# A change to a kernel

A Trainium2 kernel in raw Bass. Each change is traced through the code before it is run; then its result is given, and at the end why.

## The inputs

From the reference program:

~~~python
kernel_name = 'mk_perceiver_d1_seqx_r2_eb7e4a'
~~~

The reference program's inputs, by name, type and shape:

~~~text
x: float32 [8, 64, 512]
ctx_1024: float32 [8, 1601, 512]
L0_xattn_Wq: float32 [512, 512]
L0_xattn_bq: float32 [512]
L0_xattn_Wkv: float32 [512, 1024]
L0_xattn_bkv: float32 [1024]
L0_xattn_Wproj: float32 [512, 512]
L0_xattn_bproj: float32 [512]
L0_attn_WQ: float32 [16, 512, 64]
L0_attn_WK: float32 [16, 512, 64]
L0_attn_WV_down: float32 [16, 512, 64]
L0_attn_WV_up: float32 [16, 64, 512]
L0_ffn_Wg: float32 [512, 8]
L0_ffn_bg: float32 [8]
L0_ffn_W1: float32 [8, 512, 2048]
L0_ffn_b1: float32 [8, 2048]
L0_ffn_W2: float32 [8, 2048, 512]
L0_ffn_b2: float32 [8, 512]
~~~

## The kernel

This version passes the check below. Parts that the changes do not touch are left out, as marked.

~~~python
import math
from contextlib import ExitStack
import concourse.bass as bass
from concourse import mybir
from concourse.alu_op_type import AluOpType as ALU
ACT = mybir.ActivationFunctionType
F32 = mybir.dt.float32
FR = mybir.dt.float32r
BF16 = mybir.dt.bfloat16
I32 = mybir.dt.int32
AX = mybir.AxisListType
def f32(ap):
    return ap.bitcast(F32)
def perceiver_kernel(nc, x_in, ctx_in, Wq, bq, Wkv, bkv, Wproj, bproj,
                     WQ, WK, WVd, WVu, Wg, bg, W1, b1, W2, b2, out):
    B, S, D = x_in.shape
    CK = ctx_in.shape[1]
    P = 128
    T = B * S
    TT = T // P
    KC = D // P
    NH = 16
    HD = D // NH
# ... lines 24 to 27 left out
    assert T == 512 and D == 512 and NT == 13 and 0 < TAIL < P
    CHUNK = [(0, 7), (7, 6)]
    SUBS = [[(0, 4), (4, 3)], [(7, 3), (10, 3)]]
# ... lines 31 to 34 left out
    PIECES = [sum(KC + n for _, n in subs) for subs in SUBS]
# ... lines 36 to 45 left out
    q_dram = [nc.dram_tensor(f"qd_{part}", [D, T], F32, kind="Internal").ap() for part in ("hi", "lo")]
    r_dram = nc.dram_tensor("chunk_factors", [2, 2, NP, T], F32, kind="Internal").ap()
    o_dram = nc.dram_tensor("o_heads", [2, NP, P, T], F32, kind="Internal").ap()
    with ExitStack() as whole:
        sems = {}
        def sem(name):
            if name not in sems:
                sems[name] = whole.enter_context(nc.semaphore(name))
            return sems[name]
# ... lines 55 to 75 left out
        EARLY, LATE, END = 512, 79520, 212640
        def norm_vector(dve, n, x, xn, tmp, tiles=range(TT), prepare=None, between=None):
            done = sem("ln_step")
            at = [7 * (n - 1)]
            def link(ins):
                at[0] += 1
                ins.then_inc(done, 1)
                dve.wait_ge(done, at[0])
            stats, mv, ve, root, rs = tmp
            g = slice(tiles[0], tiles[-1] + 1)
            for t in tiles:
                if prepare:
                    prepare(t)
                ins = nc.vector.bn_stats(stats[:, t, :], x[:, t, :])
            link(ins)
            for t in tiles:
                ins = nc.vector.bn_aggr(mv[:, t, :], stats[:, t, :])
            link(ins)
            nc.vector.tensor_scalar(ve[:, g], mv[:, g, 1], EPS, None, ALU.add).then_inc(sem("ln_var"), 1)
            if between:
                between()
            dve.wait_ge(sem("ln_root"), n)
            link(nc.vector.reciprocal(root[:, g], root[:, g]))
            link(nc.vector.tensor_tensor(rs[:, g], root[:, g], root[:, g], ALU.mult))
            link(nc.vector.tensor_tensor(rs[:, g], rs[:, g], ve[:, g], ALU.mult))
            link(nc.vector.tensor_scalar(rs[:, g], rs[:, g], -0.5, 1.5, ALU.mult, ALU.add))
            link(nc.vector.tensor_tensor(rs[:, g], rs[:, g], root[:, g], ALU.mult))
            for t in tiles:
                ins = nc.vector.tensor_scalar(xn[:, t, :], x[:, t, :], mv[:, t, 0:1], rs[:, t:t + 1],
                                              ALU.subtract, ALU.mult)
            ins.then_inc(sem("ln_done"), 1)
            assert at[0] == 7 * n
        def norm_scalar(act, n, tmp, tiles=range(TT)):
            g = slice(tiles[0], tiles[-1] + 1)
            act.wait_ge(sem("ln_var"), n)
            nc.scalar.activation(tmp[3][:, g], tmp[2][:, g], ACT.Sqrt).then_inc(sem("ln_root"), 1)
        def three(pe, out_ap, pairs):
            last = None
            for i, ((sh, sl), (mh, ml)) in enumerate(pairs):
# ... lines 115 to 126 left out
        Wkv_hi = late("Wkv_hi", [P, KC, 2 * D], FR)
        Wkv_lo = late("Wkv_lo", [P, KC, 2 * D], FR)
        Wkv_raw = sb(LATE + 4 * KC * 2 * D, "Wkv_raw", [P, KC, 2 * D])
        Ks0 = late("Ks0", [P, NP, WIDE[0]], FR)
        Vs0 = late("Vs0", [P, CHUNK[0][1], NP, P], FR)
        cT_hi, cT_lo = [None, None], [None, None]
        for s in (1, 0):
            cT_hi[s] = late(f"cT_hi{s}", [P, KC, (4 - s) * P], FR)
            cT_lo[s] = late(f"cT_lo{s}", [P, KC, (4 - s) * P], FR)
        raw = [late(f"raw{s}", [P, 4 - s, D]) for s in range(2)]
        prep = area(EARLY, 62016)
        x_tok = prep("x_tok", [P, TT, D])
        xT_hi = prep("xT_hi", [P, KC, T], FR)
        xT_lo = prep("xT_lo", [P, KC, T], FR)
        Wq_hi = prep("Wq_hi", [P, KC, D], FR)
        Wq_lo = prep("Wq_lo", [P, KC, D], FR)
        Wq_raw = sb(EARLY + 4 * 8192, "Wq_raw", [P, KC, D])
# ... lines 144 to 157 left out
        lnt1 = (early("st1", [P, TT, 6]), early("mv1", [P, TT, 2]), early("ve1", [P, TT]),
# ... lines 159 to 175 left out
        W2_hi = [sb(at, f"sW_hi{i}", [P, KC, HH * SD], FR) for i, at in enumerate(slot_at)]
        W2_lo = [sb(at + 8192, f"sW_lo{i}", [P, KC, HH * SD], FR) for i, at in enumerate(slot_at)]
        W2_raw = [sb(at + 8192, f"sW_raw{i}", [P, KC, HH * SD]) for i, at in enumerate(slot_at)]
        x_sum = sb(LATE + 32768, "x_sum", [P, TT, D])
        Wp_lo = sb(LATE + 40960, "Wp_lo", [P, KC, D], FR)
        Wp_raw = sb(LATE + 40960, "Wp_raw", [P, KC, D])
        Wp_hi = sb(LATE + 49152, "Wp_hi", [P, KC, D], FR)
# ... lines 183 to 195 left out
        zeros = small("zeros", [P, D])
# ... lines 197 to 202 left out
        bpr = sb(LATE + 116736, "bpr", [P, D])
        xn2 = sb(LATE + 102400, "xn2", [P, TT, D])
# ... lines 205 to 207 left out
        def sub_cols(c, s):
            t0, n = SUBS[c][s]
            valid = sum(tile_rows(t) for t in range(t0, t0 + n))
            return valid, valid + valid % 2
# ... lines 212 to 219 left out
        def first_kv_bank(n):
            return bank((3, 7, 2)[n % 3] if n < 7 else (3, 2)[n % 2])
# ... lines 222 to 237 left out
        def program(block):
# ... lines 239 to 248 left out
            def load_queries(sp, b, half):
                pairs = slice(4 * half, 4 * half + 4)
                for part, dst in enumerate((Qs_hi, Qs_lo)):
# ... lines 252 to 265 left out
            def _(sp):
                load_part(sp, 0, 0, 0)
                wkv = Wkv.rearrange("(k p) n -> p k n", p=P)
                for k in range(KC):
                    sp.dma_start(Wkv_raw[:, k, :], wkv[:, k, :]).then_inc(sem(f"wkv_in{k}"), 16)
                sp.dma_start(bkc[:, :], bkv[0:D].rearrange("(j r) -> r j", r=64), allow_slow_non_contiguous=True).then_inc(sem("bk_in"), 16)
                sp.dma_start(x_tok[:, :, :], x_rows).then_inc(sem("x_in"), 16)
                sp.dma_start(Wq_raw[:, :, :], Wq.rearrange("(k p) n -> p k n", p=P)).then_inc(sem("wq_in"), 16)
                sp.dma_start(bqc[:, :], bq.rearrange("(m p) -> p m", p=P), allow_slow_non_contiguous=True).then_inc(sem("bq_in"), 16)
                load_part(sp, 0, 0, 1)
                sp.wait_ge(sem("turned"), KC)
                load_part(sp, 0, 1, 0)
                sp.wait_ge(sem("turned"), 3 * KC)
# ... lines 279 to 288 left out
                    sp.wait_ge(sem("turned"), turns_before(b, 0))
                    load_part(sp, b + 1, 0, 0)
                    sp.wait_ge(sem("turned"), turns_before(b, 0) + turn_of_ctx(3) + 1)
                    load_part(sp, b + 1, 0, 1)
                    sp.wait_ge(sem("turned"), turns_before(b, 0) + turn_of_ctx(7) + 1)
# ... lines 294 to 297 left out
                    sp.wait_ge(sem("turned"), turns_before(b, 1) + turn_of_ctx(3) + 1)
# ... lines 299 to 301 left out
                    store_outputs(sp, b, 1)
                with sp.Fori(0, BE) as b:
                    units(b)
                sync_seam(sp)
                sync_heads(sp)
                sync_experts(sp)
            @block.gpsimd
            def _(pool):
                nc.gpsimd.memset(ident[:, :], 0.0).then_inc(sem("ident0"), 1)
                pool.wait_ge(sem("ident0"), 1)
                nc.gpsimd.affine_select(out=ident[:, :], in_=ident[:, :], compare_op=ALU.not_equal, fill=1.0,
                                        base=0, pattern=[[-1, P]], channel_multiplier=1) \
                    .then_inc(sem("ident_ready"), 1)
                nc.gpsimd.memset(f32(Qs_hi[:, :, :]), 0.0).then_inc(sem("q_zeroed"), 1)
                nc.gpsimd.memset(f32(Qs_lo[:, :, :]), 0.0).then_inc(sem("q_zeroed"), 1)
                nc.gpsimd.memset(factor[:, :], 0.0).then_inc(sem("f_zeroed"), 1)
                pool_seam(pool)
                pool_heads(pool)
                pool_experts(pool)
            @block.scalar
            def _(act):
                def ctx_hi(n, acc, c, s, k):
                    valid, _ = sub_cols(c, s)
                    act.wait_ge(sem("turned"), n + 1)
                    nc.scalar.copy(cT_hi[s][:, k, 0:valid], acc[:, 0:valid]) \
                        .then_inc(sem("turn_hi"), 1)
                def kv_hi(n, acc, c, piece):
                    kind, s, i = piece_of(c, piece)
                    t0, _ = SUBS[c][s]
                    o = (t0 - CHUNK[c][0]) * P
                    act.wait_ge(sem("kv_made"), n + 1)
                    if kind == "K":
                        _, wide = sub_cols(c, s)
                        for h in range(2):
                            ins = nc.scalar.activation(Ks[c][0:64, 2 * i + h, o:o + wide], acc[64 * h:64 * h + 64, 0:wide],
                                                       ACT.Identity, bias=bkc[:, 2 * i + h:2 * i + h + 1])
                    else:
                        M = tile_rows(t0 + i)
                        ins = nc.scalar.copy(Vs[c][0:M, t0 + i - CHUNK[c][0], :, 0:64],
                                             acc[0:M, :].rearrange("p (j r) -> p j r", r=64))
                    ins.then_inc(sem("kv_hi"), 1)
                def first_ctx_hi(n, c, s, k):
# ... lines 344 to 375 stand in the diff
                    act.wait_ge(sem("q_scaled"), m + 1)
                    nc.scalar.copy(q_hi[:, m, :], q_sb[:, m, :]).then_inc(sem("q_hi"), 1)
                for k in range(KC):
                    first_kv_hi(8 + k)
                    first_ctx_hi(3 * KC + k, 1, 0, k)
                for n in range(12, KV_FIRST):
                    first_kv_hi(n)
                act.wait_ge(sem("q_out"), 32)
                act.sem_inc(sem("p_exp"), 1)
                def unit(b, c, turn0, ctx, beside=None):
                    kv0, pair0 = kv_before(b, c), pairs_before(b, c)
                    first = slots_of(1 - c)
                    def probs_hi(i, q):
                        n = turn_of_probs(i, q, ctx)
                        acc = bank(P_BANKS[q])
                        tiles = prob_groups(c)[q]
                        full = [t for t in tiles if tile_rows(CHUNK[c][0] + t) == P]
                        act.wait_ge(sem("turned"), turn0 + n + 1)
                        ins = nc.scalar.copy(PT[:, full[0]:full[-1] + 1, 0, :],
                                             acc[:, 0:P * len(full)].rearrange("p (t r) -> p t r", r=P))
                        if len(full) < len(tiles):
                            ins = nc.scalar.copy(PT[0:TAIL, tiles[-1], 0, :],
                                                 acc[0:TAIL, P * len(full):P * len(tiles)])
                        ins.then_inc(sem("turn_hi"), 1)
                    for i in range(STEPS):
                        if i >= 1:
                            probs_hi(i, 0)
                            probs_hi(i, 1)
                        if i < NP:
                            act.wait_ge(sem("s_max"), pair0 + i + 1)
                            nc.scalar.activation(Pr[:, i % 2, 0:VALID[c]], S_cols(c, 0, VALID[c]), ACT.Exp,
                                                 bias=stat[:, 0, c, i:i + 1], accum_out=stat[:, 1, c, i:i + 1]) \
                                .then_inc(sem("p_exp"), 1)
                        if ctx:
                            for n in range(first[i], first[i + 1]):
                                kv_hi(kv0 + n, kv_bank(1 - c, n), 1 - c, n)
                                if n == first[i] and i < ctx:
                                    cc, s = (1 - c, 1) if i < KC else (c, 0)
                                    ctx_hi(turn0 + turn_of_ctx(i), bank(C_BANK), cc, s, i % KC)
                        if beside:
                            beside(i)
                with act.Fori(0, BE) as b:
                    unit(b, 0, turns_before(b, 0), 2 * KC)
                    unit(b, 1, turns_before(b, 1), 2 * KC)
                unit(BE, 0, turns_before(BE, 0), KC, beside=lambda i: scalar_factors(act, i))
                unit(BE, 1, turns_before(BE, 0) + LAST_TURNS, 0, beside=lambda i: scalar_beside(act, i))
                scalar_seam(act)
                scalar_heads(act)
                scalar_experts(act)
            @block.vector
            def _(dve):
                def ctx_lo(n, acc, c, s, k):
                    valid, _ = sub_cols(c, s)
                    dve.wait_ge(sem("turn_hi"), n + 1)
                    nc.vector.tensor_tensor(cT_lo[s][:, k, 0:valid], acc[:, 0:valid],
                                            f32(cT_hi[s][:, k, 0:valid]), ALU.subtract).then_inc(sem("turn_lo"), 1)
                def kv_lo(n, acc, c, piece):
                    kind, s, i = piece_of(c, piece)
                    t0, _ = SUBS[c][s]
                    o = (t0 - CHUNK[c][0]) * P
                    dve.wait_ge(sem("kv_hi"), n + 1)
                    if kind == "K":
                        _, wide = sub_cols(c, s)
                        for h in range(2):
                            j = 2 * i + h
                            ins = nc.vector.scalar_tensor_tensor(
                                out=Ks[c][64:128, j, o:o + wide], in0=acc[64 * h:64 * h + 64, 0:wide],
                                scalar=bkc[:, j:j + 1], in1=f32(Ks[c][0:64, j, o:o + wide]),
                                op0=ALU.add, op1=ALU.subtract)
                    else:
                        M, t = tile_rows(t0 + i), t0 + i - CHUNK[c][0]
                        ins = nc.vector.tensor_tensor(Vs[c][0:M, t, :, 64:128],
                                                      acc[0:M, :].rearrange("p (j r) -> p j r", r=64),
                                                      f32(Vs[c][0:M, t, :, 0:64]), ALU.subtract)
                    ins.then_inc(sem("kv_lo"), 1)
                def first_ctx_lo(n, c, s, k):
# ... lines 452 to 487 stand in the diff
                for m in range(KC):
                    dve.wait_ge(sem("q_made"), m + 1)
                    nc.vector.tensor_scalar(q_sb[:, m, :], bank(Q_BANKS[m]), bqc[:, m:m + 1], QK_SCALE,
                                            ALU.add, ALU.mult).then_inc(sem("q_scaled"), 1)
                for m in range(KC):
                    dve.wait_ge(sem("q_hi"), m + 1)
                    nc.vector.tensor_tensor(q_lo[:, m, :], q_sb[:, m, :], f32(q_hi[:, m, :]), ALU.subtract) \
                        .then_inc(sem("q_split"), 1)
                for k in range(KC):
                    first_kv_lo(8 + k)
                    first_ctx_lo(3 * KC + k, 1, 0, k)
                for n in range(12, KV_FIRST):
                    first_kv_lo(n)
                dve.wait_ge(sem("q_out"), 32)
                dve.sem_inc(sem("o_summed"), 1)
                def unit(b, c, turn0, ctx, beside=None):
                    kv0, pair0 = kv_before(b, c), pairs_before(b, c)
                    first = slots_of(1 - c)
                    def probs_lo(i, q):
                        n = turn_of_probs(i, q, ctx)
                        acc = bank(P_BANKS[q])
                        tiles = prob_groups(c)[q]
                        full = [t for t in tiles if tile_rows(CHUNK[c][0] + t) == P]
                        dve.wait_ge(sem("turn_hi"), turn0 + n + 1)
                        ins = nc.vector.tensor_tensor(PT[:, full[0]:full[-1] + 1, 1, :],
                                                      acc[:, 0:P * len(full)].rearrange("p (t r) -> p t r", r=P),
                                                      f32(PT[:, full[0]:full[-1] + 1, 0, :]), ALU.subtract)
                        if len(full) < len(tiles):
                            ins = nc.vector.tensor_tensor(PT[0:TAIL, tiles[-1], 1, :],
                                                          acc[0:TAIL, P * len(full):P * len(tiles)],
                                                          f32(PT[0:TAIL, tiles[-1], 0, :]), ALU.subtract)
                        ins.then_inc(sem("turn_lo"), 1)
                    for i in range(STEPS):
                        if i < NP:
                            dve.wait_ge(sem("s_made"), pair0 + i + 1)
                            nc.vector.tensor_reduce(stat[:, 0, c, i:i + 1], S_cols(c, 0, VALID[c]), AX.X, ALU.max,
                                                    negate=True).then_inc(sem("s_max"), 1)
                        if i >= 1:
                            probs_lo(i, 0)
                            probs_lo(i, 1)
                        if ctx:
                            for n in range(first[i], first[i + 1]):
# ... lines 530 to 556 left out
            def _(pe):
                def turn_ctx(n, acc, b, c, s, k):
                    t0, tiles = SUBS[c][s]
                    if k == 0:
                        pe.wait_ge(sem(f"raw_in{s}"), raw_count(b, c, s))
                    pe.wait_ge(sem("turn_lo"), n - 2)
                    for i in range(tiles):
                        M = tile_rows(t0 + i)
                        ins = nc.tensor.matmul(acc[:, i * P:i * P + M],
                                               raw[s][0:M, i, k * P:(k + 1) * P], ident[0:M, 0:M],
                                               is_transpose=True, start=True, stop=True)
                    ins.then_inc(sem("turned"), 1)
                def make_kv(acc, c, piece):
                    kind, s, i = piece_of(c, piece)
                    t0, _ = SUBS[c][s]
                    if kind == "K":
                        _, wide = sub_cols(c, s)
                        cols = slice(i * P, (i + 1) * P)
                        ins = three(pe, acc[:, 0:wide],
                                    [((Wkv_hi[:, k, cols], Wkv_lo[:, k, cols]),
                                      (cT_hi[s][:, k, 0:wide], cT_lo[s][:, k, 0:wide])) for k in range(KC)])
                    else:
                        M = tile_rows(t0 + i)
                        rows = slice(i * P, i * P + M)
                        ins = three(pe, acc[0:M, :],
                                    [((cT_hi[s][:, k, rows], cT_lo[s][:, k, rows]),
                                      (Wkv_hi[:, k, D:2 * D], Wkv_lo[:, k, D:2 * D])) for k in range(KC)])
                    ins.then_inc(sem("kv_made"), 1)
                pe.wait_ge(sem("ident_ready"), 1)
                pe.wait_ge(sem("raw_in0"), 16)
                for k in range(KC):
                    if k >= 3:
                        pe.wait_ge(sem("turn_lo"), k - 2)
                    for i in range(SUBS[0][0][1]):
                        ins = nc.tensor.matmul(first_turn_bank(k)[:, i * P:(i + 1) * P],
                                               raw[0][:, i, k * P:(k + 1) * P], ident[:, :],
                                               is_transpose=True, start=True, stop=True)
                    ins.then_inc(sem("turned"), 1)
                def first_turn_ctx(n, c, s, k):
                    turn_ctx(n, first_turn_bank(n), 0, c, s, k)
                def turn_x(k):
                    if k == 0:
                        pe.wait_ge(sem("ln_done"), 1)
                    pe.wait_ge(sem("turn_lo"), KC + k - 2)
                    for t in range(TT):
                        ins = nc.tensor.matmul(first_turn_bank(KC + k)[:, t * P:(t + 1) * P],
# ... lines 603 to 628 stand in the diff
                    three(pe, bank(Q_BANKS[m]), [((Wq_hi[:, k, cols], Wq_lo[:, k, cols]), (xT_hi[:, k, :], xT_lo[:, k, :]))
                                                 for k in range(KC)]).then_inc(sem("q_made"), 1)
                pe.wait_ge(sem("turn_lo"), 3 * KC)
                for n in range(8, KV_FIRST):
                    pe.wait_ge(sem("kv_lo"), n - 1)
                    make_kv(first_kv_bank(n), 0, n)
                    if n < 8 + KC:
                        first_turn_ctx(3 * KC + n - 8, 1, 0, n - 8)
                pe.wait_ge(sem("q_scaled"), KC)
                def unit(b, c, turn0, ctx, beside=None):
                    kv0, pair0 = kv_before(b, c), pairs_before(b, c)
                    first = slots_of(1 - c)
                    def scores(i):
                        pe.wait_ge(sem("p_exp"), pair0 + i + 1)
                        if i == 0:
                            pe.wait_ge(sem("kv_lo"), kv0 - SUBS[c][1][1])
                        if c == 0 and i % 4 == 0:
                            pe.wait_ge(sem(f"q_in{i // 4}"), b * 128 + 128)
                        for part, Q in enumerate((Qs_hi, Qs_lo)):
                            for k0, k1 in ((0, HALF[c]), (HALF[c], WIDE[c])):
                                ins = nc.tensor.matmul(S_cols(c, k0, k1), Q[:, i, :], Ks[c][:, i, k0:k1],
                                                       start=(part == 0), stop=(part == 1))
                        ins.then_inc(sem("s_made"), 1)
                    def turn_probs(i, q):
                        if q == 0:
                            pe.wait_ge(sem("p_exp"), pair0 + i + 1)
                        pe.wait_ge(sem("turn_lo"), turn0 + (q - 1 if i == 1 else turn_of_probs(i - 1, q, ctx) + 1))
                        tiles = prob_groups(c)[q]
                        for t in tiles:
                            M, at = tile_rows(CHUNK[c][0] + t), (t - tiles[0]) * P
                            ins = nc.tensor.matmul(bank(P_BANKS[q])[0:M, at:at + P],
                                                   Pr[:, (i - 1) % 2, t * P:t * P + M], ident[:, :],
                                                   is_transpose=True, start=True, stop=True)
                        ins.then_inc(sem("turned"), 1)
                    def outputs(i):
                        if i == 1:
                            pe.wait_ge(sem("kv_lo"), kv0)
                        pe.wait_ge(sem("turn_lo"), turn0 + turn_of_probs(i, 1, ctx) + 1)
                        pe.wait_ge(sem("o_summed"), pair0 + i)
                        for t in range(CHUNK[c][1]):
                            M = tile_rows(CHUNK[c][0] + t)
                            ins = nc.tensor.matmul(psO_heads, Vs[c][0:M, t, i - 1, :],
# ... lines 671 to 673 left out
                    for i in range(STEPS):
# ... lines 675 to 679 left out
                        if ctx:
                            for n in range(first[i], first[i + 1]):
                                pe.wait_ge(sem("kv_lo"), kv0 + (n if n == 5 and PIECES[1 - c] == 15 else n - 1))
                                if n in (0, KC + SUBS[1 - c][0][1]):
                                    pe.wait_ge(sem("turn_lo"), turn0 + (turn_of_ctx(KC - 1) + 1 if n else 0))
# ... lines 685 to 715 left out
        sorted_x = nc.dram_tensor("sorted_x", [ROWS * P, D], F32, kind="Internal").ap()
        sorted_out = nc.dram_tensor("sorted_out", [ROWS * P, D], F32, kind="Internal").ap()
# ... lines 718 to 742 left out
        FIRST, LAST = slice(0, T - P), slice(T - P, T)
        NEW = slice(OLD, T)
        spread_bank = bank(7).rearrange("p (c m t) -> p c m t", c=2, m=KC)
        def load_head_weights(sp, w):
            kind, half = UNITS2[w]
            heads = slice(HH * half, HH * half + HH)
            if kind == "U":
                rows = WVu[heads].rearrange("n d e -> (n d) e")
            for k in range(KC):
                if kind == "U":
                    ins = sp.dma_start(W2_raw[w % SLOTS2][:, k, :], rows[k * P:(k + 1) * P, :])
                else:
                    W = {"Q": WQ, "K": WK, "V": WVd}[kind]
                    ins = sp.dma_start(W2_raw[w % SLOTS2][:, k, :].rearrange("p (n d) -> p n d", d=SD),
                                       W[heads, k * P:(k + 1) * P, :].rearrange("n p d -> p n d"))
                ins.then_inc(sem(f"sw_in{w % SLOTS2}"), 16)
        def head_weights_hi(act, w):
            act.wait_ge(sem(f"sw_in{w % SLOTS2}"), 64 * (w // SLOTS2 + 1))
            nc.scalar.copy(W2_hi[w % SLOTS2][:, :, :], W2_raw[w % SLOTS2][:, :, :]).then_inc(sem("sw_hi"), 1)
        def sync_seam(sp):
# ... lines 763 to 776 left out
            sp.wait_ge(sem("turned"), turns_before(BE, 0) + turn_of_ctx(KC - 1) + 1)
            load_old_outputs(1)
            sp.wait_ge(sem("kv_made"), KV_LAST + KC + SUBS[1][0][1])
# ... lines 780 to 786 left out
            sp.wait_ge(sem("kv_made"), KV_LAST + PIECES[1])
# ... lines 788 to 795 left out
            sp.dma_start(bvc[:, :], bkv[D:2 * D].rearrange("(m p) -> p m", p=P),
# ... lines 797 to 805 left out
        def pool_seam(pool):
            pool.wait_ge(sem("kv_made"), KV_LAST + PIECES[1])
# ... lines 808 to 814 left out
            for h in range(2):
                rows = slice(64 * h, 64 * h + 64)
# ... lines 817 to 822 left out
                for jj in range(2):
                    cols = slice(64 * jj + HD * h, 64 * jj + HD * (h + 1))
                    nc.gpsimd.memset(spread7[rows, jj, cols], 1.0).then_inc(sem("masks_ready"), 1)
# ... lines 826 to 840 left out
        def scalar_factors(act, i):
# ... lines 842 to 844 left out
            elif i == 5:
                act.wait_ge(sem("f_made"), 1)
                nc.scalar.copy(factorT[:, :], bank(C_BANK)[:, 0:P]).then_inc(sem("f_turned"), 1)
# ... lines 848 to 852 left out
        def scalar_beside(act, i):
            if i == 3:
                act.wait_ge(sem("wp_in"), 16)
                nc.scalar.copy(Wp_hi[:, :, :], Wp_raw[:, :, :]).then_inc(sem("wp_hi"), 1)
            elif i in (4, 5):
                scalar_old_hi(act, 2 * (i - 4))
                scalar_old_hi(act, 2 * (i - 4) + 1)
            elif i == 6:
                head_weights_hi(act, 0)
            elif i == 7:
                act.wait_ge(sem("shifted7"), 1)
                nc.scalar.activation(part7[:, :, :], part7[:, :, :], ACT.Exp).then_inc(sem("exp7"), 1)
            elif i == 8:
                head_weights_hi(act, 1)
        def scalar_seam(act):
            act.wait_ge(sem("joined7"), 1)
            nc.scalar.copy(oT_hi[:, :, NEW], o7[:, 0, 1, :, :]).then_inc(sem("oT_hi"), 1)
            def turned_hi(k):
                act.wait_ge(sem("x2_turned"), k + 1)
                nc.scalar.copy(x2T_hi[:, k, FIRST], bank(X_BANKS[k])[:, FIRST]).then_inc(sem("x2_hi"), 1)
            norm_scalar(act, 2, lnt2, FIRST_TILES)
            turned_hi(0)
            turned_hi(1)
            norm_scalar(act, 3, lnt2, LAST_TILE)
# ... lines 877 to 879 left out
            nc.scalar.copy(x2T_hi[:, :, LAST], psS[:, :, LAST]).then_inc(sem("x2_hi"), 1)
        def vector_factors(dve, i):
            if i == 0:
# ... lines 883 to 885 left out
                nc.vector.tensor_tensor(part_f[:, :, :, :], top[:, :, :].unsqueeze(2).broadcast_to([P, BE, 2, NP]),
                                        stats[:, :, 0, :, :], ALU.subtract).then_inc(sem("f_shifted"), 1)
            elif i == 2:
# ... lines 889 to 902 left out
        def vector_old_lo(dve, m):
            dve.wait_ge(sem("oT_hi"), m + 1)
            nc.vector.scalar_tensor_tensor(out=oT_lo[:, m, 0:OLD], in0=oA[0][:, 0, m, :], scalar=bvc[:, m:m + 1],
                                           in1=f32(oT_hi[:, m, 0:OLD]), op0=ALU.add, op1=ALU.subtract) \
                .then_inc(sem("oT_lo"), 1)
        def vector_beside(dve, i):
            if i == 3:
                dve.wait_ge(sem("wp_hi"), 1)
                nc.vector.tensor_tensor(Wp_lo[:, :, :], Wp_raw[:, :, :], f32(Wp_hi[:, :, :]), ALU.subtract) \
                    .then_inc(sem("wp_lo"), 1)
            elif i in (4, 5):
                vector_old_lo(dve, 2 * (i - 4))
                vector_old_lo(dve, 2 * (i - 4) + 1)
            elif i == 6:
                dve.wait_ge(sem("x_again"), 16)
                dve.wait_ge(sem("bp_in"), 16)
                nc.vector.tensor_tensor(x_sum[:, :, :], x_sum[:, :, :],
                                        bpr[:, :].unsqueeze(1).broadcast_to([P, TT, D]), ALU.add) \
                    .then_inc(sem("x_base"), 1)
            elif i == 7:
# ... lines 923 to 926 left out
                nc.vector.tensor_tensor(part7[:, :, :], top7[:, :].unsqueeze(1).broadcast_to([P, 2, NP]),
                                        stat[:, 0, :, :], ALU.subtract).then_inc(sem("shifted7"), 1)
        def vector_seam(dve):
# ... lines 930 to 964 left out
            nc.vector.tensor_tensor(oT_lo[:, :, NEW], o7[:, 0, 1, :, :], f32(oT_hi[:, :, NEW]), ALU.subtract) \
                .then_inc(sem("oT_lo"), 1)
            dve.wait_ge(sem("x_1"), TT - 1)
            norm_vector(dve, 2, x_sum, xn2, lnt2, FIRST_TILES)
            first_sum(TT - 1)
            dve.wait_ge(sem("x_1"), TT)
            norm_vector(dve, 3, x_sum, xn2, lnt2, LAST_TILE)
            for k in range(KC):
                dve.wait_ge(sem("x2_hi"), k + 1)
                nc.vector.tensor_tensor(x2T_lo[:, k, FIRST], bank(X_BANKS[k])[:, FIRST], f32(x2T_hi[:, k, FIRST]),
                                        ALU.subtract).then_inc(sem("x2_lo"), 1)
            dve.wait_ge(sem("x2_hi"), KC + 1)
            nc.vector.tensor_tensor(x2T_lo[:, :, LAST], psS[:, :, LAST], f32(x2T_hi[:, :, LAST]),
                                    ALU.subtract).then_inc(sem("x2_lo"), 1)
# ... lines 979 to 981 left out
        def tensor_factors(pe, i):
            if i == 5:
                pe.wait_ge(sem("factors"), 2)
                pe.wait_ge(sem("turn_lo"), turns_before(BE, 0) + turn_of_ctx(KC - 1) + 1)
                nc.tensor.matmul(bank(C_BANK)[:, 0:P], factor[:, :], ident[:, :],
                                 is_transpose=True, start=True, stop=True).then_inc(sem("f_made"), 1)
        def project(pe, t, ms):
            cols = slice(t * P, (t + 1) * P)
            for m in ms:
                if t == 0:
                    pe.wait_ge(sem("oT_lo"), m + 1)
                nc.tensor.matmul(bank(O_BANKS[t]), oT_hi[:, m, cols], Wp_hi[:, m, :], start=(m == 0), stop=False)
                nc.tensor.matmul(bank(O_BANKS[t]), oT_hi[:, m, cols], Wp_lo[:, m, :], start=False, stop=False)
                ins = nc.tensor.matmul(bank(O_BANKS[t]), oT_lo[:, m, cols], Wp_hi[:, m, :], start=False,
# ... lines 996 to 998 left out
        def tensor_beside(pe, i):
# ... lines 1000 to 1002 left out
            elif i == 7:
                project(pe, 0, (2, 3))
            elif i == 8:
# ... lines 1006 to 1032 left out
        def sync_heads(sp):
# ... lines 1034 to 1040 left out
            for rows_of in (sorted_x, sorted_out):
                sp.dma_start(rows_of.rearrange("(r p) d -> p r d", p=P),
                             zeros[:, :].unsqueeze(1).broadcast_to([P, ROWS, D])).then_inc(sem("sorted_zeroed"), 16)
        def pool_heads(pool):
            def split_lo(w):
                pool.wait_ge(sem("sw_hi"), w + 1)
                nc.gpsimd.tensor_tensor(W2_lo[w % SLOTS2][:, :, :], W2_raw[w % SLOTS2][:, :, :],
                                        f32(W2_hi[w % SLOTS2][:, :, :]), ALU.subtract).then_inc(sem("sw_lo"), 1)
# ... lines 1049 to 1065 left out
        def scalar_heads(act):
            def q_hi_of(half, j):
                use = USE_Q[half] + j
                act.wait_ge(sem("b_made"), use + 1)
                nc.scalar.copy(QT_hi[:, j, :], use_bank(use)).then_inc(sem("b_hi"), 1)
            def k_hi_of(half, j):
                use = USE_K[half] + j
                act.wait_ge(sem("b_made"), use + 1)
                nc.scalar.copy(KT_hi[:, j, :], use_bank(use)).then_inc(sem("b_hi"), 1)
            def v_hi_of(half, j):
                use = USE_T[half] + j
                act.wait_ge(sem("b_made"), use + 1)
                nc.scalar.copy(vT_hi[half][:, j, :], use_bank(use)).then_inc(sem("b_hi"), 1)
# ... lines 1079 to 1109 left out
        def vector_heads(dve):
# ... lines 1111 to 1115 left out
            def q_lo_of(half, j):
                dve.wait_ge(sem("b_hi"), 2 * HP * half + j + 1)
                nc.vector.tensor_tensor(QT_lo[:, j, :], use_bank(USE_Q[half] + j), f32(QT_hi[:, j, :]),
                                        ALU.subtract).then_inc(sem("b_done"), 1)
            def k_lo_of(half, j):
                dve.wait_ge(sem("b_hi"), 2 * HP * half + HP + j + 1)
                nc.vector.tensor_tensor(KT_lo[:, j, :], use_bank(USE_K[half] + j), f32(KT_hi[:, j, :]),
                                        ALU.subtract).then_inc(sem("b_done"), 1)
            def v_lo_of(half, j):
                dve.wait_ge(sem("b_hi"), 4 * HP + HP * half + j + 1)
                nc.vector.tensor_tensor(vT_lo[half][:, j, :], use_bank(USE_T[half] + j), f32(vT_hi[half][:, j, :]),
                                        ALU.subtract).then_inc(sem("b_done"), 1)
            def scores_of(half, i):
# ... lines 1129 to 1133 left out
                for h in range(2):
                    rows = slice(64 * h, 64 * h + 64)
# ... lines 1136 to 1147 left out
            def softmax(half, between):
                link(nc.vector.tensor_scalar(SE[:, :, :], SC[:, :, :], 0.0, FMIN, ALU.is_equal, ALU.mult))
                between(0)
                nc.vector.tensor_tensor(SC[:, :, :], SC[:, :, :], SE[:, :, :], ALU.add).then_inc(sem("s_masked"), 1)
                between(1)
                dve.wait_ge(sem("s_masked"), half + 1)
                link(nc.vector.tensor_reduce(smax[:, :], SC[:, :, :], AX.X, ALU.max))
                nc.vector.tensor_tensor(SE[:, :, :], SC[:, :, :],
                                        smax[:, :].unsqueeze(2).broadcast_to([P, SG, SD]), ALU.subtract) \
                    .then_inc(sem("s_shifted"), 1)
                between(2)
                dve.wait_ge(sem("s_diag"), half + 1)
                link(nc.vector.tensor_reduce(sdiag[:, :], on_diag, AX.X, ALU.add))
                nc.vector.tensor_tensor(sdiag[:, :], sdiag[:, :], smax[:, :], ALU.subtract) \
                    .then_inc(sem("s_shifted"), 1)
                between(3)
# ... lines 1164 to 1178 left out
            def next_queries(i):
                if i < 2:
                    q_lo_of(1, i)
                elif i == 2:
# ... lines 1183 to 1203 left out
        def tensor_heads(pe):
# ... lines 1205 to 1212 left out
            def columns(kind, half, use0):
                at = slot_ready(UNITS2.index((kind, half)))
                for j in range(HP):
                    cols = slice(j * P, (j + 1) * P)
                    three(pe, take(use0 + j), [((W2_hi[at][:, k, cols], W2_lo[at][:, k, cols]),
                                                (x2T_hi[:, k, :], x2T_lo[:, k, :])) for k in range(KC)]) \
                        .then_inc(sem("b_made"), 1)
            def values(half):
                at = slot_ready(UNITS2.index(("V", half)))
                for t in range(TT):
                    cols = slice(t * P, (t + 1) * P)
                    three(pe, take(USE_V[half] + t), [((x2T_hi[:, k, cols], x2T_lo[:, k, cols]),
                                                       (W2_hi[at][:, k, :], W2_lo[at][:, k, :])) for k in range(KC)]) \
                        .then_inc(sem("b_made"), 1)
            def score_banks(half, i):
# ... lines 1228 to 1231 left out
                _, w = score_place(i)
                window = slice(2 * w * P, 2 * (w + 1) * P)
                for r in range(2):
                    keys = slice((2 * w + r) * P, (2 * w + r + 1) * P)
                    at = slice(2 * P * r, 2 * P * (r + 1))
                    for n, (K, Q) in enumerate(((KT_hi, QT_hi), (KT_hi, QT_lo), (KT_lo, QT_hi))):
                        for h in range(2):
                            rows = slice(64 * h, 64 * h + 64)
# ... lines 1240 to 1251 left out
            def up(half, t):
                at = slot_ready(UNITS2.index(("U", half)))
                cols = slice(t * P, (t + 1) * P)
                for j in range(HP):
# ... lines 1256 to 1258 left out
                    vh, vl = vT_hi[half][:, j, cols], vT_lo[half][:, j, cols]
# ... lines 1260 to 1284 left out
        NE, _, H = W1.shape
# ... lines 1286 to 1290 left out
        UNIT_OF = {u: n for n, u in enumerate(UNIT_ORDER)}
        RING = 4
        assert len(UNIT_ORDER) == UNITS == 2 * RING and QT == 4 and D == 512 and TT == 4
        wu_raw = [sb(EARLY + 8192 * i, f"wu_raw{i}", [P, 4, D]) for i in range(RING)]
        wu_hi = [sb(EARLY + 32768 + 8192 * v if v < RING else LATE + 40960 + 8192 * (v - RING), f"wu_hi{v}",
                    [P, 4, D], FR) for v in range(UNITS)]
        wu_lo = [sb(LATE + 8192 * v if v < RING else LATE + 73728 + 8192 * (v - RING), f"wu_lo{v}",
                    [P, 4, D], FR) for v in range(UNITS)]
        xn3 = sb(LATE + 106496, "xn3", [P, TT, D])
        kept = area(LATE + 106496, LATE + 114688)
        xg = kept("xg", [P, D])
        b2row = kept("b2row", [P, D])
        eo = kept("eo", [P, D])
# ... lines 1304 to 1331 left out
        before = gating("before", [P, P], BF16)
# ... lines 1333 to 1374 left out
        def first_weights_hi(act, v):
# ... lines 1376 to 1378 left out
            nc.scalar.copy(wu_hi[v][:, :, :], wu_raw[v % RING][:, :, :]).then_inc(sem("wu_hi_done"), 1)
        def first_weights_lo(dve, v):
            dve.wait_ge(sem("wu_hi_done"), v + 1)
            nc.vector.tensor_tensor(wu_lo[v][:, :, :], wu_raw[v % RING][:, :, :], f32(wu_hi[v][:, :, :]),
                                    ALU.subtract).then_inc(sem("wu_lo_done"), 1)
        def sync_experts(sp):
            def load_unit(e, v):
                which, q = UNIT_ORDER[v]
                W = (W1 if which == "1" else W2)[bass.ds(e, 1)].rearrange("a r c -> (a r) c")
                src = W[:, q * 512:(q + 1) * 512] if which == "1" else W[q * 512:(q + 1) * 512, :]
# ... lines 1389 to 1410 left out
            for part, b1_part in enumerate((b1_hi, b1_lo)):
# ... lines 1412 to 1487 left out
        def scalar_experts(act):
            act.wait_ge(sem("wg_in"), 16)
            nc.scalar.copy(Wg_hi[:, :, :], Wg_raw[:, :, :]).then_inc(sem("wg_hi"), 1)
            act.wait_ge(sem("b1_in"), 16)
            nc.scalar.copy(b1_hi[:, :], b1_raw[:, :]).then_inc(sem("b1_hi"), 1)
# ... lines 1493 to 1497 left out
            def turned_hi(k):
                act.wait_ge(sem("x_turned"), k + 1)
                nc.scalar.copy(x3T_hi[:, k, FIRST], bank(X_BANKS[k])[:, FIRST]).then_inc(sem("x_turned_hi"), 1)
            norm_scalar(act, 4, lnt3, FIRST_TILES)
            turned_hi(0)
            turned_hi(1)
            norm_scalar(act, 5, lnt3, LAST_TILE)
# ... lines 1505 to 1507 left out
            nc.scalar.copy(x3T_hi[:, :, LAST], psS[:, :, LAST]).then_inc(sem("x_turned_hi"), 1)
# ... lines 1509 to 1516 left out
            def gathered_hi(t):
                act.wait_ge(sem("g_turned"), t + 1)
                nc.scalar.copy(gT_hi[:, :, :], bank(6).rearrange("p (k s) -> p k s", s=P)).then_inc(sem("g_hi"), 1)
# ... lines 1520 to 1522 left out
            def tile(e, t, change):
                def unit_hi(v):
# ... lines 1525 to 1529 left out
                    nc.scalar.copy(wu_hi[v][:, :, :], wu_raw[v % RING][:, :, :]).then_inc(sem("wu_hi_done"), 1)
# ... lines 1531 to 1535 left out
                def hidden_hi(q):
# ... lines 1537 to 1539 left out
                    nc.scalar.copy(h_hi[:, q % 2, :, :], bank(4 + q % 2).rearrange("p (c s) -> p c s", s=P)) \
# ... lines 1541 to 1559 left out
        def vector_experts(dve):
# ... lines 1561 to 1567 left out
            nc.vector.tensor_tensor(Wg_lo[:, :, :], Wg_raw[:, :, :], f32(Wg_hi[:, :, :]), ALU.subtract) \
                .then_inc(sem("wg_lo"), 1)
            dve.wait_ge(sem("b1_hi"), 1)
            nc.vector.tensor_tensor(b1_lo[:, :], b1_raw[:, :], f32(b1_hi[:, :]), ALU.subtract) \
# ... lines 1572 to 1574 left out
            norm_vector(dve, 4, x_sum, xn3, lnt3, FIRST_TILES, prepare=sum_in, between=lambda: second_sum(TT - 1))
            dve.wait_ge(sem("x_2"), TT)
            def first_turned():
                for k in range(KC):
                    dve.wait_ge(sem("x_turned_hi"), k + 1)
                    nc.vector.tensor_tensor(x3T_lo[:, k, FIRST], bank(X_BANKS[k])[:, FIRST], f32(x3T_hi[:, k, FIRST]),
                                            ALU.subtract).then_inc(sem("x_turned_lo"), 1)
            norm_vector(dve, 5, x_sum, xn3, lnt3, LAST_TILE)
            first_turned()
            dve.wait_ge(sem("x_turned_hi"), KC + 1)
            nc.vector.tensor_tensor(x3T_lo[:, :, LAST], psS[:, :, LAST], f32(x3T_hi[:, :, LAST]),
                                    ALU.subtract).then_inc(sem("x_turned_lo"), 1)
# ... lines 1587 to 1613 left out
            tt(gate[:, :, :], logits, over_e(top_logit[:, :]), ALU.subtract).then_inc(sem("g_shifted"), 1)
# ... lines 1615 to 1624 left out
            link(stt(out=low[:, :, :], in0=at_e[:, :, :], scalar=FAR, in1=hot[:, :, :],
                     op0=ALU.subtract, op1=ALU.mult))
# ... lines 1627 to 1635 left out
            ts(place[:, 1, :], ends[:, 1, :], 1.0, None, ALU.subtract).then_inc(sem("placed"), 1)
            link(nc.vector.tensor_copy(first_i[:, :], start_at[:, :]))
            tt(last_i[:, :], start_at[:, :], more[:, :], ALU.add).then_inc(sem("table_ready"), 1)
            def gathered_lo(t):
                dve.wait_ge(sem("g_hi"), t + 1)
                nc.vector.tensor_tensor(gT_lo[:, :, :], bank(6).rearrange("p (k s) -> p k s", s=P),
                                        f32(gT_hi[:, :, :]), ALU.subtract).then_inc(sem("g_lo"), 1)
# ... lines 1643 to 1664 left out
            def tile(e, t, change):
                def unit_lo(v):
# ... lines 1667 to 1669 left out
                    nc.vector.tensor_tensor(wu_lo[v][:, :, :], wu_raw[v % RING][:, :, :], f32(wu_hi[v][:, :, :]),
                                            ALU.subtract).then_inc(sem("wu_lo_done"), 1)
                def hidden_lo(q):
                    dve.wait_ge(sem("h_hi"), t * QT + q + 1)
                    nc.vector.tensor_tensor(h_lo[:, q % 2, :, :], bank(4 + q % 2).rearrange("p (c s) -> p c s", s=P),
                                            f32(h_hi[:, q % 2, :, :]), ALU.subtract).then_inc(sem("h_lo"), 1)
# ... lines 1676 to 1700 left out
        def tensor_experts(pe):
            def logits(cols, k):
                nc.tensor.matmul(bank(4)[0:NE, cols], Wg_hi[:, k, :], x3T_hi[:, k, cols], start=(k == 0), stop=False)
                nc.tensor.matmul(bank(4)[0:NE, cols], Wg_lo[:, k, :], x3T_hi[:, k, cols], start=False, stop=False)
                return nc.tensor.matmul(bank(4)[0:NE, cols], Wg_hi[:, k, :], x3T_lo[:, k, cols], start=False,
# ... lines 1706 to 1755 left out
            def tile(e, t, change):
                def layer1(q):
                    v = UNIT_OF[("1", q)]
                    pe.wait_ge(sem("wu_lo_done"), e * UNITS + v + 1)
                    cols = slice(q * 512, (q + 1) * 512)
                    nc.tensor.matmul(bank(q), ones_r[:, :], b1rows[:, cols], start=True, stop=False)
# ... lines 1762 to 1811 left out
def kernel(**inputs):
# ... lines 1813 to 1822 left out
    for i, (shape, dtype) in enumerate(_OUTS):
# ... lines 1824 to 1829 left out
~~~

## The check

Each version is built for the chip and then run in the instruction-level simulator with its race detector on. The run must end, and the outputs must be finite and agree with the reference within bounds. A version can fail by a data race, a semaphore race, a deadlock, NaN or inf, wrong values, a read of memory that it has not written, or a refusal by the build. The simulator fills memory that was never written with NaN and refuses most reads of bytes that still belong to an earlier tile. The race detector takes semaphore waits and drains, with what follows from them, as order. Queue order serves between TensorE's matmuls and transposes, except in the row-tile case below; on another engine it does not order a compute instruction's write after an earlier compute instruction's read, whatever the distance. It also counts as data races, when nothing orders them, two engines on one PSUM bank and 32-partition quadrant, reads included; two matmuls from different row tiles of one tiling mode into one bank and quadrant; and two Pool instructions in which different Q7 cores both read or both write the same 16 partitions, the cores being counted from each operand's start partition. A wait on an engine's compute instruction covers its earlier compute instructions. Most reads of SBUF or PSUM bytes last written under another tensor's name are refused, padding included.

## Change 1, to the kernel above

~~~diff
--- before.py
+++ after.py
@@ -344,32 +344,38 @@
                     ctx_hi(n, first_turn_bank(n), c, s, k)
                 def first_kv_hi(n):
                     kv_hi(n, first_kv_bank(n), 0, n)
-                act.wait_ge(sem("bk_in"), 16)
+                def wkv_hi(half, k):
+                    cols = slice(D * half, D * half + D)
+                    act.wait_ge(sem(f"wkv_in{k}"), 16)
+                    nc.scalar.copy(Wkv_hi[:, k, cols], Wkv_raw[:, k, cols]).then_inc(sem("wkv_hi"), 1)
                 for k in range(KC):
                     first_ctx_hi(k, 0, 0, k)
-                for k in range(KC):
-                    act.wait_ge(sem(f"wkv_in{k}"), 16)
-                    nc.scalar.copy(Wkv_hi[:, k, :], Wkv_raw[:, k, :]).then_inc(sem("wkv_hi"), 1)
+                    wkv_hi(0, k)
+                act.wait_ge(sem("bk_in"), 16)
                 first_kv_hi(0)
+                wkv_hi(1, 0)
+                wkv_hi(1, 1)
                 first_kv_hi(1)
-                norm_scalar(act, 1, lnt1)
+                wkv_hi(1, 2)
+                wkv_hi(1, 3)
                 first_kv_hi(2)
                 first_kv_hi(3)
+                norm_scalar(act, 1, lnt1)
                 act.wait_ge(sem("wq_in"), 16)
                 nc.scalar.copy(Wq_hi[:, :, :], Wq_raw[:, :, :]).then_inc(sem("wq_hi"), 1)
                 def x_hi(k):
                     act.wait_ge(sem("turned"), KC + k + 1)
                     nc.scalar.copy(xT_hi[:, k, :], first_turn_bank(KC + k)).then_inc(sem("turn_hi"), 1)
                 first_kv_hi(4)
+                first_kv_hi(5)
                 x_hi(0)
                 x_hi(1)
-                first_kv_hi(5)
+                first_kv_hi(6)
                 x_hi(2)
                 x_hi(3)
-                first_kv_hi(6)
+                first_kv_hi(7)
                 first_ctx_hi(2 * KC + 0, 0, 1, 0)
                 first_ctx_hi(2 * KC + 1, 0, 1, 1)
-                first_kv_hi(7)
                 first_ctx_hi(2 * KC + 2, 0, 1, 2)
                 first_ctx_hi(2 * KC + 3, 0, 1, 3)
                 for m in range(KC):
@@ -452,36 +458,41 @@
                     ctx_lo(n, first_turn_bank(n), c, s, k)
                 def first_kv_lo(n):
                     kv_lo(n, first_kv_bank(n), 0, n)
-                dve.wait_ge(sem("bk_in"), 16)
+                def wkv_lo(half, k):
+                    cols = slice(D * half, D * half + D)
+                    dve.wait_ge(sem("wkv_hi"), KC * half + k + 1)
+                    nc.vector.tensor_tensor(Wkv_lo[:, k, cols], Wkv_raw[:, k, cols], f32(Wkv_hi[:, k, cols]),
+                                            ALU.subtract).then_inc(sem("wkv_lo"), 1)
                 for k in range(KC):
                     first_ctx_lo(k, 0, 0, k)
-                for k in range(KC):
-                    dve.wait_ge(sem("wkv_hi"), k + 1)
-                    nc.vector.tensor_tensor(Wkv_lo[:, k, :], Wkv_raw[:, k, :], f32(Wkv_hi[:, k, :]), ALU.subtract) \
-                        .then_inc(sem("wkv_lo"), 1)
+                    wkv_lo(0, k)
+                dve.wait_ge(sem("bk_in"), 16)
                 first_kv_lo(0)
+                wkv_lo(1, 0)
+                wkv_lo(1, 1)
                 first_kv_lo(1)
+                wkv_lo(1, 2)
+                wkv_lo(1, 3)
+                first_kv_lo(2)
                 dve.wait_ge(sem("x_in"), 16)
-                norm_vector(dve, 1, x_tok, x_tok, lnt1)
-                first_kv_lo(2)
-                first_kv_lo(3)
-                dve.wait_ge(sem("wq_hi"), 1)
-                nc.vector.tensor_tensor(Wq_lo[:, :, :], Wq_raw[:, :, :], f32(Wq_hi[:, :, :]), ALU.subtract) \
-                    .then_inc(sem("wq_lo"), 1)
+                norm_vector(dve, 1, x_tok, x_tok, lnt1, between=lambda: first_kv_lo(3))
                 def x_lo(k):
                     dve.wait_ge(sem("turn_hi"), KC + k + 1)
                     nc.vector.tensor_tensor(xT_lo[:, k, :], first_turn_bank(KC + k), f32(xT_hi[:, k, :]), ALU.subtract) \
                         .then_inc(sem("turn_lo"), 1)
                 first_kv_lo(4)
+                first_kv_lo(5)
                 x_lo(0)
                 x_lo(1)
-                first_kv_lo(5)
+                dve.wait_ge(sem("wq_hi"), 1)
+                nc.vector.tensor_tensor(Wq_lo[:, :, :], Wq_raw[:, :, :], f32(Wq_hi[:, :, :]), ALU.subtract) \
+                    .then_inc(sem("wq_lo"), 1)
+                first_kv_lo(6)
                 x_lo(2)
                 x_lo(3)
-                first_kv_lo(6)
+                first_kv_lo(7)
                 first_ctx_lo(2 * KC + 0, 0, 1, 0)
                 first_ctx_lo(2 * KC + 1, 0, 1, 1)
-                first_kv_lo(7)
                 first_ctx_lo(2 * KC + 2, 0, 1, 2)
                 first_ctx_lo(2 * KC + 3, 0, 1, 3)
                 dve.wait_ge(sem("bq_in"), 16)
@@ -603,26 +614,35 @@
                                                x_tok[:, t, k * P:(k + 1) * P], ident[:, :],
                                                is_transpose=True, start=True, stop=True)
                     ins.then_inc(sem("turned"), 1)
-                pe.wait_ge(sem("turn_lo"), KC)
-                pe.wait_ge(sem("wkv_lo"), KC)
-                for n in range(8):
+                _, wide = sub_cols(0, 0)
+                for k in range(KC):
+                    pe.wait_ge(sem("turn_lo"), k + 1)
+                    pe.wait_ge(sem("wkv_lo"), k + 1)
+                    for n, (W, C) in enumerate(((Wkv_hi, cT_hi), (Wkv_lo, cT_hi), (Wkv_hi, cT_lo))):
+                        ins = nc.tensor.matmul(first_kv_bank(0)[:, 0:wide], W[:, k, 0:P], C[0][:, k, 0:wide],
+                                               start=(k == 0 and n == 0), stop=(k == KC - 1 and n == 2))
+                ins.then_inc(sem("kv_made"), 1)
+                for n in range(1, 8):
                     if n >= 3:
                         pe.wait_ge(sem("kv_lo"), n - 2 if n < 7 else n - 1)
+                    if n == KC:
+                        pe.wait_ge(sem("wkv_lo"), 2 * KC)
                     make_kv(first_kv_bank(n), 0, n)
-                    if n == 4:
+                    if n == 5:
                         turn_x(0)
                         turn_x(1)
-                    elif n == 5:
+                    elif n == 6:
                         turn_x(2)
                         turn_x(3)
-                    elif n == 6:
+                    elif n == 7:
                         first_turn_ctx(2 * KC + 0, 0, 1, 0)
                         first_turn_ctx(2 * KC + 1, 0, 1, 1)
-                    elif n == 7:
+                pe.wait_ge(sem("wq_lo"), 1)
+                pe.wait_ge(sem("turn_lo"), 2 * KC)
+                for m in range(KC):
+                    if m == 1:
                         first_turn_ctx(2 * KC + 2, 0, 1, 2)
                         first_turn_ctx(2 * KC + 3, 0, 1, 3)
-                pe.wait_ge(sem("wq_lo"), 1)
-                for m in range(KC):
                     if m == 3:
                         pe.wait_ge(sem("q_scaled"), 1)
                     cols = slice(m * P, (m + 1) * P)
~~~

### Trace

1. Hunk by hunk.
 - ACT: the `Wkv_hi` copy becomes eight half-row copies, `wkv_hi(half, k)`, each raising `wkv_hi`. The first four are interleaved with context turns 0..3. `bk_in` is waited later, `norm_scalar` moves behind `first_kv_hi(3)`, and kv pieces 5, 6 and 7 move one place earlier.
 - DVE: the mirror of this with `wkv_lo`. `first_kv_lo(3)` runs inside `norm_vector` through `between`, and `Wq_lo` moves behind `x_lo(1)`.
 - PE: piece 0 is an explicit k loop in bank 3, gated per k. A wait for `2 * KC` on `wkv_lo` stands at n == 4. The turns shift by one piece, a wait of 8 on `turn_lo` precedes the queries, and turns 10 and 11 move between queries m=0 and m=1.

2. Semaphore counts for the weights. ACT raises `wkv_hi` in the order (0,0),(0,1),(0,2),(0,3),(1,0),(1,1),(1,2),(1,3). DVE waits `KC * half + k + 1`: 1, 2, 3, 4, 5, 6, 7, 8 in the same order. Each wait therefore names its own copy. `wkv_lo` reaches 4 after half 0 and 8 after half 1, and only DVE raises it in the printed lines.

3. `Wkv_lo` and `Wkv_raw` share an address: `Wkv_hi` takes 4*4*1024 = 16384 bytes, `Wkv_lo` follows, and `Wkv_raw` sits at LATE+16384. Does ACT read raw bytes already written under the lo name? `wkv_hi(1, k)` reads columns 512..1023 of row k, while `wkv_lo(0, k)` wrote columns 0..511. The bytes are disjoint. `wkv_lo(1, k)` overwrites its half only after `wkv_hi` has counted ACT's read, and it reads exactly the bytes that it overwrites. The DMA data is ordered through `wkv_in{k}`, ACT and `wkv_hi`.

4. PE piece 0. At k=0 it waits `turn_lo` 1 and `wkv_lo` 1, then reads columns 0:128 of both weight parts and `cT_hi/lo[0][:, 0, 0:512]`. At k=3 both waits are 4. The start flag is set once (k=0, n=0) and stop once (k=3, n=2). Turns 0..3 are all issued before the group opens, so no other PE write lands inside it. One `kv_made` increment follows the twelve matmuls, which keeps the later totals. The out AP is 512 fp32, one bank.

5. Pieces 1..3 read K columns 128..511, which half 0 covers. Piece 4 is the first V piece and reads columns 512..1023; `if n == KC` waits 8 before it. All halves are ready then.

6. Can piece 0 in bank 3 meet a turn bank? ACT and DVE may still be reading turns 1..3 when its first matmul starts. The body of `first_turn_bank` is left out. The turn waits give a three-bank rotation (turn n waits n-2). In the old order, turn 4 was issued with pieces 2, 3 and 4 possibly pending in banks 2, 3 and 7, so from that point the turn banks stay away from those. Turn 4's wait of 2 protects the bank of turn 1. Nothing printed places turns 0..3 elsewhere. PE reaches piece 1 only after `turn_lo` 4.

7. kv banks by n: 3, 7, 2, 3, 7, 2, 3, 2. Waits: n=3 waits 1 (piece 0), n=4 waits 2 (piece 1), n=5 waits 3, n=6 waits 4 (piece 3, bank 3), n=7 waits 6 (piece 5, bank 2). Every reuse is freed by its own lo read, which itself follows ACT's hi read.

8. Is there a cycle in the first stretch? Turn 3 waits `turn_lo` 1; DVE's `ctx_lo(0)` needs only ACT's `ctx_hi(0)`. Then PE needs `wkv_lo` 1..4, which need DMA data alone. ACT reaches `kv_hi(0)` with `kv_made` 1. DVE's `wkv_lo(1, 1)` needs `wkv_hi` 6, which ACT issues before `kv_hi(1)`. No cycle there.

9. The norm. DVE raises `ln_var`, then runs `kv_lo(3)`, which waits `kv_hi` 4. ACT issues `kv_hi(3)` before `norm_scalar`, and that needs `kv_made` 4, for which PE needs only `kv_lo` 1. ACT then waits `ln_var` 1, already raised, and gives `ln_root`. Had ACT run the norm between pieces 2 and 3, that would also have resolved. The link count stays 7, so `assert at[0] == 7 * n` holds. The later read of `ve` is ordered through `ln_var`, the root on ACT and `ln_root`. The in-place write of `x_tok` follows the linked `bn_stats`.

10. Middle stretch. PE n=5 needs `kv_lo` 3; `turn_x(0)` needs `ln_done` 1. DVE finishes the norm without PE. PE n=6 needs `kv_lo` 4, raised inside the norm. `turn_x(2)` and `turn_x(3)` wait `turn_lo` 4 and 5; 5 comes from `x_lo(0)`, behind `kv_lo(5)`, whose piece was issued before the turns. DVE's `Wq_lo` waits for ACT's copy, which precedes `kv_hi(4)`. PE n=7 waits `kv_lo` 6, which DVE reached before `x_lo(0)`. Turns 8 and 9 wait 6 and 7, given by `x_lo(1)` and `x_lo(2)`. DVE's `kv_lo(6)` before `x_lo(2)` needs piece 6, issued before `turn_x(2)`.

11. Queries. PE waits `wq_lo` 1 and `turn_lo` 8, which cover both parts of Wq and of xT. Do turns 10 and 11 disturb query m=0? The old order could leave turns 9, 10 and 11 unread while queries 0..2 were written, so query and turn banks must differ. Pieces 6 and 7 hold banks 3 and 2 as before. Turn 10 waits 8, turn 11 waits 9; DVE raises 9 with `ctx_lo(8)`, which does not need the queries. DVE then gets turns 10 and 11, scales m=0, and PE's m=3 wait on `q_scaled` 1 clears.

12. Moved `bk_in`: both engines still wait before their first read of `bkc` in piece 0. `x_in` is waited before `bn_stats`. Both engines' counters `turn_hi` and `turn_lo` still run ctx 0..3, x 0..3, ctx 8..11, matching `KC + k + 1`. SP's waits on `turned` at 4 and 12 still follow the last turns of each raw buffer.

13. Operands: the copies and subtractions are SBUF to SBUF, both inputs start at partition 0, and the FR outputs have the same types as before. No tensor is added.

14. Weighing: the riskiest new access is piece 0's early accumulation in bank 3 beside live turns. The `turn_lo`/`wkv_lo` waits per k order its inputs, and the rotation keeps its bank apart, with the unseen bank tuple as the remaining doubt. No step leads to a failure, so the forecast is that the run ends with matching values.

Verdict before the run: it passes the check (chance of passing: 88 in 100).

### Result

The version passed the check. It also gave the right result on a Trainium2 chip.

## Why change 1 passed

A near version failed with a data race:

~~~text
RaceCondition: Single-core race (core 0)
READ(xT_hi_62) without proper synchronization with prior op WRITE(xT_hi_62) which is Activation instruction #29, but this READ is only synchronized with Activation instructions through #28.
Prior Instruction I-1064 : ACT TensorCopy wait:S[turned]>=8 out=[dt.float32r@xT_hi_62_set+1536:[[2048, 128], [1, 512]]] in=[dt.float32@ps_turn2_set:[[512, 128], [1, 512]]]  update:S[turn_hi]++1
[cut]
~~~

From that version to this one:

~~~diff
--- before.py
+++ after.py
@@ -639,4 +639,5 @@
                         first_turn_ctx(2 * KC + 1, 0, 1, 1)
                 pe.wait_ge(sem("wq_lo"), 1)
+                pe.wait_ge(sem("turn_lo"), 2 * KC)
                 for m in range(KC):
                     if m == 1:
~~~

The easiest place to break is the first query product. It reads `xT_hi[:, k, :]` and `xT_lo[:, k, :]` for every k, up to k=3.

In the old order, turns 10 and 11 stood before all the queries. `turn_ctx` makes them wait `turn_lo` 8 and 9, and 8 is raised by `x_lo(3)`, so those waits covered xT as well. The change puts both turns under `if m == 1`. The last `turn_lo` wait left ahead of m=0 is then turn 9's, with value 7, which covers only `x_lo(2)`. `wq_lo` does not help, since DVE raises it before `x_lo(2)`.

`pe.wait_ge(sem("turn_lo"), 2 * KC)` restores the 8. Through `x_lo(3)`, which itself waits `turn_hi` 8, it orders ACT's hi copy and DVE's lo write.

The near version lacks only this line. Its message names an ACT write at `xT_hi` offset 1536 = 3 * 512, with `turned` >= 8, which is `x_hi(3)`. The reader is synchronized only through Activation #28, likely `x_hi(2)`, which matches a `turn_lo` of 7. The reader is not named in the printed part and is likely a matmul of query m=0. `xT_lo` k=3 was likely exposed too (not run). The deciding rule comes from the check: semaphore waits give order between engines.

The trace in hindsight. The forecast was right. Step 11 decided it: a `turn_lo` of 8 covers both parts of xT. It did not say that the moved turns had carried this protection, and step 14 ranked piece 0's bank as the riskiest access instead.

Step 8 is false in "which need DMA data alone": `wkv_lo(0, k)` stands behind `first_ctx_lo(k)` on DVE, and its hi copy behind `first_ctx_hi(k)` on ACT, so it needs turn k from PE, already issued. Step 10 is false in "DVE finishes the norm without PE": `between` runs `first_kv_lo(3)`, which needs `kv_hi` 4 and so `kv_made` 4, issued earlier.

Step 6 inferred the body of `first_turn_bank`, step 3 the `late` offsets. The pass settles the bank doubt for this order.

To carry over. When turns or other instructions are moved behind a consumer on the same queue, check which of their semaphore waits also covered that consumer's operands, and recount the highest value still awaited before its first read.
